# A change to a kernel

A Trainium2 kernel in raw Bass. Each change is traced through the code before it is run; then its result is given, and at the end why.

## The inputs

From the reference program:

~~~python
kernel_name = 'mk_cond_resid_d1_seqx_r2_cf21ce'
_drawn_inputs = setup_inputs
def setup_inputs(seed: int=0):
    np.random.seed(seed)
    _w = jnp.asarray
    def _rec_inputs():
        import jax
        import jax.numpy as jnp
        _rk = jax.random.key(seed)
        x = -0.0003929 + 0.9999 * jax.random.normal(jax.random.fold_in(_rk, 1), (32, 512, 512), jnp.float32)
        _lenS = 512 - jax.random.randint(jax.random.fold_in(_rk, 7), (32,), 0, max(1, 512 // 4) + 1, jnp.int32)
        _lenS2 = 512 - jax.random.randint(jax.random.fold_in(_rk, 8), (32,), 0, max(1, 512 // 4) + 1, jnp.int32)
        fside_Bx1x1024x16_0 = 0.00222621 + 0.99962 * jax.random.normal(jax.random.fold_in(_rk, 11), (32, 1, 512, 16), jnp.float32)
        cond_1024 = -0.00745576 + 0.997402 * jax.random.normal(jax.random.fold_in(_rk, 12), (32, 512), jnp.float32)
        return (x, fside_Bx1x1024x16_0, cond_1024)
    x, fside_Bx1x1024x16_0, cond_1024 = _rec_inputs()
    def _L0_cond_setup():
        import jax, jax.numpy as jnp
        import numpy as np
        B, F_, IN, OUT, R = (32, 256, 512, 512, 16)
        key = jax.random.key(seed)
        ks = jax.random.split(key, 6)
        x = jax.random.normal(ks[0], (B, F_, IN), dtype=jnp.float32)
        u = jax.random.normal(ks[1], (B, 1, OUT, R), dtype=jnp.float32)
        v = jax.random.normal(ks[2], (B, 1, IN, R), dtype=jnp.float32)
        b = jax.random.normal(ks[3], (B, 1, OUT), dtype=jnp.float32)
        lim = 1.0 / np.sqrt(IN)
        W = jax.random.uniform(ks[4], (OUT, IN), minval=-lim, maxval=lim, dtype=jnp.float32)
        fc_bias = jax.random.uniform(ks[5], (OUT,), minval=-lim, maxval=lim, dtype=jnp.float32)
        return {'x': x, 'u': u, 'v': v, 'b': b, 'W': W, 'fc_bias': fc_bias}
    _L0_cond_all = _L0_cond_setup()
    _L0_cond_in = {k: v for k, v in _L0_cond_all.items() if k in ('W', 'fc_bias')}
    del _L0_cond_all
    return {'x': x, 'fside_Bx1x1024x16_0': fside_Bx1x1024x16_0, 'cond_1024': cond_1024, 'L0_cond_W': _L0_cond_in['W'], 'L0_cond_fc_bias': _L0_cond_in['fc_bias']}
def setup_inputs(seed=0):
    import zlib
    import numpy as np
    out = dict(_drawn_inputs(seed))
    spreads = {}
    factors = {'fside_Bx1x1024x16_0': 8.0, 'L0_cond_fc_bias': 3.98}
    for name, (base, spread) in spreads.items():
        noise = np.random.default_rng([zlib.crc32(name.encode()), seed]).standard_normal(out[name].shape)
        drawn = base * np.exp(spread * noise) if base else spread * noise
        out[name] = jnp.asarray(drawn.astype(out[name].dtype))
    for name, factor in factors.items():
        out[name] = (out[name] * factor).astype(out[name].dtype)
    return out
~~~

## The kernel

This version passes the check below.

~~~python
from contextlib import ExitStack
import concourse.bass as bass
from concourse import mybir
P = 128
UNROLL = 4
def cond_residual_kernel(nc, x_t, w_t, factors, cond, fc_bias, out_t):
    fp32 = mybir.dt.float32
    fp32r = mybir.dt.float32r
    ALU = mybir.AluOpType
    ACT = mybir.ActivationFunctionType
    BATCHES, FEATURES, ROWS = x_t.shape
    CHUNKS = FEATURES // P
    GROUPS = BATCHES // UNROLL
    RANK = factors.shape[0] // UNROLL
    UPDATE_SCALE = 1.0 / (FEATURES * RANK)
    X_SLOTS = UNROLL
    SLOTS = 2
    TILES = 2
    TILE = P // TILES
    STACK_DMAS = 5 * TILES
    HALF = CHUNKS // 2
    PIECEWISE = 2
    WARM_UPS = 5
    PHASES = ((0, 1), (2, 3), (1, 0), (3, 2))
    ctx = ExitStack()
    with ctx:
        def sb(name, shape, dt):
            return ctx.enter_context(nc.sbuf_tensor(name, shape, dt))
        def ps(name, shape, dt):
            return ctx.enter_context(nc.psum_tensor(name, shape, dt))
        def sem(name):
            return ctx.enter_context(nc.semaphore(name))
        base_w = sb("base_w", [P, CHUNKS, FEATURES], fp32)
        full_w = sb("full_w", [P, CHUNKS, FEATURES], fp32)
        w_high = [sb(f"w_high{s}", [P, CHUNKS, FEATURES], fp32r) for s in range(SLOTS)]
        w_low = [sb(f"w_low{s}", [P, CHUNKS, FEATURES], fp32r) for s in range(SLOTS)]
        x_in = [sb(f"x_in{s}", [P, CHUNKS, ROWS], fp32) for s in range(X_SLOTS)]
        x_high = [sb(f"x_high{s}", [P, CHUNKS, ROWS], fp32r) for s in range(SLOTS)]
        x_low = [sb(f"x_low{s}", [P, CHUNKS, ROWS], fp32r) for s in range(SLOTS)]
        result = [sb(f"result{s}", [P, CHUNKS, ROWS], fp32) for s in range(SLOTS)]
        f_first = sb("f_first", [RANK, FEATURES], fp32)
        f_parts = sb("f_parts", [UNROLL * RANK, GROUPS, 3, FEATURES], fp32)
        f_stack = [sb(f"f_stack{s}", [P, 2, FEATURES], fp32r) for s in range(SLOTS)]
        cond_sb = sb("cond_sb", [P, BATCHES, CHUNKS], fp32)
        fc_sb = sb("fc_sb", [P, CHUNKS], fp32)
        bias = sb("bias", [P, BATCHES * CHUNKS], fp32)
        idle = sb("idle", [P, ROWS], mybir.dt.bfloat16)
        idle_gelu = sb("idle_gelu", [P, 1], fp32)
        update = ps("update", [P, CHUNKS, FEATURES], fp32)
        y = [ps(f"y{m}", [P, ROWS], fp32) for m in range(CHUNKS)]
        f_first_loaded = sem("f_first_loaded")
        f_loaded = [sem("f_loaded_group0"), sem("f_loaded_rest")]
        bias_loaded = sem("bias_loaded")
        w_loaded = [sem(f"w_loaded{c}") for c in range(CHUNKS)]
        x_first_loaded = [sem(f"x_first_loaded{c}") for c in range(CHUNKS)]
        x_loaded = [sem(f"x_loaded{s}") for s in range(X_SLOTS)]
        f_high_ready = sem("f_high_ready")
        f_low_ready = sem("f_low_ready")
        stacked = [sem(f"stacked{s}") for s in range(SLOTS)]
        bias_ready = sem("bias_ready")
        idle_zeroed = sem("idle_zeroed")
        update_ready = sem("update_ready")
        full_w_ready = sem("full_w_ready")
        w_high_ready = sem("w_high_ready")
        w_low_ready = sem("w_low_ready")
        x_high_ready = sem("x_high_ready")
        x_low_ready = sem("x_low_ready")
        half_summed = sem("half_summed")
        y_ready = sem("y_ready")
        gelu_ready = sem("gelu_ready")
        result_ready = sem("result_ready")
        stored = [sem(f"stored{s}") for s in range(SLOTS)]
        def made(b):
            if isinstance(b, int) and b < PIECEWISE:
                return CHUNKS * (b + 1)
            return CHUNKS * PIECEWISE + b - (PIECEWISE - 1)
        def piecewise(t, j):
            return isinstance(t, int) and UNROLL * t + j < PIECEWISE
        def batch_chunks(dram, b, chunks):
            return dram[bass.ds(b, 1)].rearrange("a (p c) f -> p (a c) f", c=CHUNKS)[:, chunks, :]
        def groups(engine, step):
            for j in range(UNROLL):
                step(0, j)
            with engine.Fori(1, GROUPS - 1) as t:
                for j in range(UNROLL):
                    step(t, j)
            for j in range(UNROLL):
                step(GROUPS - 1, j)
        def is_first(t, j):
            return isinstance(t, int) and t == 0 and j == 0
        def is_last(t, j):
            return isinstance(t, int) and t == GROUPS - 1 and j == UNROLL - 1
        def is_whole(t, j):
            return piecewise(t, j) or is_last(t, j)
        def half_rows(half):
            return slice(half * TILE, (half + 1) * TILE)
        def next_batch(t, j):
            return t + (j + 1) // UNROLL, (j + 1) % UNROLL
        def previous_batch(t, j):
            return (t, j - 1) if j else (t - 1, UNROLL - 1)
        block = ctx.enter_context(nc.Block())
        @block.sync
        def _(sp):
            def load_x(t, j):
                sp.dma_start(x_in[j][:, :, :],
                             batch_chunks(x_t, UNROLL * t + j, slice(0, CHUNKS))).then_inc(x_loaded[j], 16)
            def stack_factors(t, j):
                parts = f_parts[j * RANK:(j + 1) * RANK, bass.ds(t, 1), :, :].rearrange("r a h i -> r (a h) i")
                slot = j % SLOTS
                high, low = parts[:, 0:1, :], parts[:, 1:2, :]
                for copy in range(TILES):
                    row = copy * TILE
                    for g, sides, pair in ((0, slice(0, 2), high.to_broadcast([RANK, 2, FEATURES])),
                                           (1, slice(0, 2), parts[:, 0:2, :]),
                                           (2, slice(0, 1), low), (2, slice(1, 2), high),
                                           (3, slice(0, 2), low.to_broadcast([RANK, 2, FEATURES]))):
                        sp.dma_start(f_stack[slot][row + g * RANK:row + (g + 1) * RANK, sides, :].bitcast(fp32),
                                     pair).then_inc(stacked[slot], 16)
            sp.dma_start(f_first[:, :], factors[0:RANK, 0, :]).then_inc(f_first_loaded, 16)
            for c in range(CHUNKS):
                sp.dma_start(base_w[:, c, :], w_t[:, c, :]).then_inc(w_loaded[c], 16)
            load_x(0, 1)
            sp.dma_start(cond_sb[:, :, :], cond).then_inc(bias_loaded, 16)
            sp.dma_start(fc_sb[:, :], fc_bias).then_inc(bias_loaded, 16)
            sp.wait_ge(f_low_ready, 1)
            stack_factors(0, 1)
            stack_factors(0, 2)
            sp.dma_start(f_parts[:, 1:GROUPS, 2, :], factors[:, 1:GROUPS, :]).then_inc(f_loaded[1], 16)
            for j in range(2, X_SLOTS):
                load_x(0, j)
            def step(t, j):
                b = UNROLL * t + j
                last_group = isinstance(t, int) and t == GROUPS - 1
                if not (last_group and j >= UNROLL - 3):
                    t3, j3 = t + (j + 3) // UNROLL, (j + 3) % UNROLL
                    sp.wait_ge(update_ready, made(b + 1))
                    stack_factors(t3, j3)
                parts = [slice(0, HALF), slice(HALF, CHUNKS)]
                if is_last(t, j):
                    parts[1:] = [slice(m, m + 1) for m in range(HALF, CHUNKS)]
                for n, part in enumerate(parts):
                    sp.wait_ge(result_ready, 2 * b + n + 1)
                    sp.dma_start(batch_chunks(out_t, b, part),
                                 result[j % SLOTS][:, part, :]).then_inc(stored[j % SLOTS], 16)
                if j == 0 and not last_group:
                    sp.wait_ge(f_low_ready, t + 2)
                if not last_group:
                    load_x(t + 1, j)
            groups(sp, step)
            sp.wait_ge(stored[0], 2 * 16 * BATCHES // SLOTS)
            sp.wait_ge(stored[1], 2 * 16 * BATCHES // SLOTS + 16 * (HALF - 1))
        @block.scalar
        def _(act):
            def split_factors(t):
                act.wait_ge(f_loaded[0 if isinstance(t, int) and t == 0 else 1], 16)
                nc.scalar.activation(f_parts[:, bass.ds(t, 1), 0, :].bitcast(fp32r),
                                     f_parts[:, bass.ds(t, 1), 2, :], ACT.Copy).then_inc(f_high_ready, 1)
            def split_x(t, j):
                act.wait_ge(x_loaded[j], 16 * (t + 1) if j else 16 * t)
                b = UNROLL * t + j
                if not (isinstance(t, int) and b < SLOTS):
                    act.wait_ge(y_ready, CHUNKS * (b - 1))
                nc.scalar.activation(x_high[j % SLOTS][:, :, :], x_in[j][:, :, :],
                                     ACT.Copy).then_inc(x_high_ready, 1)
            def split_w(t, j):
                act.wait_ge(full_w_ready, made(UNROLL * t + j))
                nc.scalar.activation(w_high[j % SLOTS][:, :, :], full_w[:, :, :],
                                     ACT.Copy).then_inc(w_high_ready, 1)
            def high_pieces(b, c):
                if b == 0:
                    act.wait_ge(x_first_loaded[c], 16)
                else:
                    act.wait_ge(x_loaded[b], 16)
                nc.scalar.activation(x_high[b][:, c, :], x_in[b][:, c, :], ACT.Copy).then_inc(x_high_ready, 1)
                act.wait_ge(full_w_ready, CHUNKS * b + c + 1)
                nc.scalar.activation(w_high[b][:, c, :], full_w[:, c, :], ACT.Copy).then_inc(w_high_ready, 1)
            def gelu(t, j, m):
                b = UNROLL * t + j
                act.wait_ge(y_ready, CHUNKS * b + (m if is_whole(t, j) else m // TILES * TILES + 1) + 1)
                if m == 0 and not (isinstance(t, int) and b < SLOTS):
                    act.wait_ge(stored[j % SLOTS], 2 * 16 * (UNROLL // SLOTS * t + j // SLOTS))
                if m == 0 and is_first(t, j):
                    act.wait_ge(bias_ready, 1)
                nc.scalar.activation(result[j % SLOTS][:, m, :], y[m][:, :], ACT.Gelu,
                                     bias=bias[:, bass.ds(b * CHUNKS + m, 1)]).then_inc(gelu_ready, 1)
            for c in range(CHUNKS):
                act.dma_start(x_in[0][:, c, :],
                              x_t[0].rearrange("(p c) f -> p c f", c=CHUNKS)[:, c, :]).then_inc(x_first_loaded[c], 16)
                if c == 0:
                    act.dma_start(f_parts[:, 0, 2, :], factors[:, 0, :]).then_inc(f_loaded[0], 16)
            act.wait_ge(idle_zeroed, 1)
            nc.scalar.activation(idle_gelu[:, :], idle[:, 0:1], ACT.Gelu)
            for c in range(CHUNKS):
                high_pieces(0, c)
                if c == 0:
                    split_factors(0)
            def step(t, j):
                b = UNROLL * t + j
                last_group = isinstance(t, int) and t == GROUPS - 1
                tn, jn = next_batch(t, j)
                tp, jp = previous_batch(t, j)
                if not is_first(t, j) and not is_whole(tp, jp):
                    for m in range(TILES, CHUNKS):
                        gelu(tp, jp, m)
                if piecewise(tn, jn):
                    for c in range(CHUNKS // 2):
                        high_pieces(b + 1, c)
                elif not is_last(t, j):
                    split_x(tn, jn)
                    split_w(tn, jn)
                for m in range(CHUNKS if is_whole(t, j) else TILES):
                    gelu(t, j, m)
                if piecewise(tn, jn):
                    for c in range(CHUNKS // 2, CHUNKS):
                        high_pieces(b + 1, c)
                if j == 0 and not last_group:
                    split_factors(t + 1)
            groups(act, step)
        @block.vector
        def _(dve):
            def low_part(out, whole, high, ready):
                nc.vector.tensor_tensor(out, whole, high.bitcast(fp32), ALU.subtract).then_inc(ready, 1)
            def full_weights(chunks):
                nc.vector.scalar_tensor_tensor(full_w[:, chunks, :], update[:, chunks, :], UPDATE_SCALE,
                                               base_w[:, chunks, :], ALU.mult, ALU.add).then_inc(full_w_ready, 1)
            def low_factors(t):
                dve.wait_ge(f_high_ready, t + 1)
                low_part(f_parts[:, bass.ds(t, 1), 1, :].bitcast(fp32r), f_parts[:, bass.ds(t, 1), 2, :],
                         f_parts[:, bass.ds(t, 1), 0, :], f_low_ready)
            def pieces(b, c):
                n, one = CHUNKS * b + c + 1, slice(c, c + 1)
                dve.wait_ge(update_ready, n)
                if b == 0:
                    dve.wait_ge(w_loaded[c], 16)
                else:
                    dve.wait_ge(w_high_ready, n - CHUNKS)
                    dve.wait_ge(w_low_ready, n - CHUNKS)
                full_weights(one)
                dve.wait_ge(x_high_ready, n)
                low_part(x_low[b][:, one, :], x_in[b][:, one, :], x_high[b][:, one, :], x_low_ready)
                dve.wait_ge(w_high_ready, n)
                low_part(w_low[b][:, one, :], full_w[:, one, :], w_high[b][:, one, :], w_low_ready)
            for c in range(CHUNKS):
                pieces(0, c)
                if c == 0:
                    low_factors(0)
            dve.wait_ge(bias_loaded, 2 * 16)
            nc.vector.tensor_tensor(bias[:, :].rearrange("p (b m) -> p b m", m=CHUNKS), cond_sb[:, :, :],
                                    fc_sb[:, :].rearrange("p (a m) -> p a m", a=1)
                                    .to_broadcast([P, BATCHES, CHUNKS]), ALU.add).then_inc(bias_ready, 1)
            def add_x(t, j, chunks):
                dve.wait_ge(gelu_ready, CHUNKS * (UNROLL * t + j) + chunks.stop)
                part = result[j % SLOTS][:, chunks, :]
                nc.vector.tensor_tensor(part, part, x_in[j][:, chunks, :], ALU.add).then_inc(result_ready, 1)
            def finish_previous(t, j):
                if not is_first(t, j):
                    add_x(*previous_batch(t, j), slice(HALF, CHUNKS))
                if j == 1 and not (isinstance(t, int) and t == GROUPS - 1):
                    low_factors(t + 1)
            def step(t, j):
                b = UNROLL * t + j
                tn, jn = next_batch(t, j)
                slot = jn % SLOTS
                if piecewise(tn, jn):
                    for c in range(CHUNKS):
                        pieces(b + 1, c)
                elif not is_last(t, j):
                    dve.wait_ge(update_ready, made(b + 1))
                    dve.wait_ge(w_high_ready, made(b))
                    dve.wait_ge(w_low_ready, made(b))
                    full_weights(slice(0, CHUNKS))
                if not piecewise(t, j):
                    finish_previous(t, j)
                if not is_last(t, j) and not piecewise(tn, jn):
                    dve.wait_ge(x_high_ready, made(b + 1))
                    low_part(x_low[slot][:, :, :], x_in[jn][:, :, :], x_high[slot][:, :, :], x_low_ready)
                    dve.wait_ge(w_high_ready, made(b + 1))
                    low_part(w_low[slot][:, :, :], full_w[:, :, :], w_high[slot][:, :, :], w_low_ready)
                if piecewise(t, j):
                    finish_previous(t, j)
                add_x(t, j, slice(0, HALF))
            groups(dve, step)
            for m in range(HALF, CHUNKS):
                add_x(GROUPS - 1, UNROLL - 1, slice(m, m + 1))
        @block.gpsimd
        def _(pool):
            nc.gpsimd.memset(idle[:, :], 0.0).then_inc(idle_zeroed, 1)
        @block.tensor
        def _(pe):
            def high_high(slot, m, c):
                nc.tensor.matmul(y[m][:, :], w_high[slot][:, c, m * P:(m + 1) * P], x_high[slot][:, c, :],
                                 start=(c == 0), stop=False)
            def high_low(slot, m, c):
                nc.tensor.matmul(y[m][:, :], w_high[slot][:, c, m * P:(m + 1) * P], x_low[slot][:, c, :],
                                 start=False, stop=False)
            def low_high(slot, m, c):
                mm = nc.tensor.matmul(y[m][:, :], w_low[slot][:, c, m * P:(m + 1) * P], x_high[slot][:, c, :],
                                      start=False, stop=(c == CHUNKS - 1))
                if c == CHUNKS - 1:
                    mm.then_inc(y_ready, 1)
            def half_product(w, x, half, m, c, first, last):
                rows = half_rows(half)
                return nc.tensor.matmul(y[m][:, :], w[rows, c, m * P:(m + 1) * P], x[rows, c, :],
                                        start=first, stop=last)
            def halves(b, slot, phase):
                tiles = PHASES[phase]
                opens = phase < CHUNKS // TILES
                if opens:
                    pe.wait_ge(gelu_ready, CHUNKS * (b - 1) + max(tiles) + 1)
                else:
                    pe.wait_ge(half_summed, CHUNKS * (b - PIECEWISE) + max(tiles) + 1)
                for c in range(CHUNKS):
                    for half, m in enumerate(tiles):
                        half_product(w_high[slot], x_high[slot], half, m, c, opens and c == 0, False)
                    for half, m in enumerate(tiles):
                        half_product(w_high[slot], x_low[slot], half, m, c, False, False)
                if phase == 0:
                    pe.wait_ge(w_low_ready, made(b))
                for c in range(CHUNKS):
                    for half, m in enumerate(tiles):
                        mm = half_product(w_low[slot], x_high[slot], half, m, c, False,
                                          not opens and c == CHUNKS - 1)
                        if c == CHUNKS - 1:
                            mm.then_inc(half_summed if opens else y_ready, 1)
            def piece(b, c):
                n = CHUNKS * b + c + 1
                if c == CHUNKS - 1:
                    pe.wait_ge(x_low_ready, n)
                    pe.wait_ge(w_low_ready, n)
                    for m in range(CHUNKS):
                        high_high(b, m, c)
                        high_low(b, m, c)
                        low_high(b, m, c)
                    return
                pe.wait_ge(x_high_ready, n)
                pe.wait_ge(w_high_ready, n)
                for m in range(CHUNKS):
                    if b > 0 and c == 0:
                        pe.wait_ge(gelu_ready, CHUNKS * (b - 1) + m + 1)
                    high_high(b, m, c)
                pe.wait_ge(x_low_ready, n)
                for m in range(CHUNKS):
                    high_low(b, m, c)
                pe.wait_ge(w_low_ready, n)
                for m in range(CHUNKS):
                    low_high(b, m, c)
            def first_update(c):
                nc.tensor.matmul(update[:, c, :], f_first[:, c * P:(c + 1) * P], f_first[:, :],
                                 start=True, stop=True).then_inc(update_ready, 1)
            def rank_update(t, j):
                slot = j % SLOTS
                b = UNROLL * t + j
                uses = UNROLL // SLOTS * t + (j // SLOTS + 1 if slot else j // SLOTS)
                pe.wait_ge(stacked[slot], 16 * STACK_DMAS * uses)
                pe.wait_ge(full_w_ready, made(b - 1))
                for c in range(CHUNKS):
                    rows = half_rows(c % TILES)
                    mm = nc.tensor.matmul(update[:, c, :], f_stack[slot][rows, 0, c * P:(c + 1) * P],
                                          f_stack[slot][rows, 1, :], start=True, stop=True)
                    if piecewise(t, j) or c == CHUNKS - 1:
                        mm.then_inc(update_ready, 1)
            pe.wait_ge(idle_zeroed, 1)
            for _ in range(WARM_UPS):
                nc.tensor.matmul(y[0][:, :], idle[:, 0:P], idle[:, :], start=True, stop=True)
            pe.wait_ge(f_first_loaded, 16)
            for c in range(CHUNKS - 1):
                first_update(c)
            for c in range(CHUNKS):
                if c == 1:
                    first_update(CHUNKS - 1)
                if c == CHUNKS // 2:
                    rank_update(0, 1)
                piece(0, c)
            def step(t, j):
                b = UNROLL * t + j
                slot = j % SLOTS
                if is_first(t, j):
                    return
                if piecewise(t, j):
                    for c in range(CHUNKS):
                        if c == CHUNKS // 2:
                            rank_update(*next_batch(t, j))
                        piece(b, c)
                    return
                if not is_last(t, j):
                    rank_update(*next_batch(t, j))
                pe.wait_ge(w_high_ready, made(b))
                pe.wait_ge(x_low_ready, made(b))
                if not is_last(t, j):
                    for phase in range(CHUNKS):
                        halves(b, slot, phase)
                    return
                for m in range(CHUNKS):
                    pe.wait_ge(gelu_ready, CHUNKS * (b - 1) + m + 1)
                    for c in range(CHUNKS):
                        high_high(slot, m, c)
                        high_low(slot, m, c)
                    if m == 0:
                        pe.wait_ge(w_low_ready, made(b))
                    for c in range(CHUNKS):
                        low_high(slot, m, c)
            groups(pe, step)
def kernel(x, fside_Bx1x1024x16_0, cond_1024, L0_cond_W, L0_cond_fc_bias):
    import numpy as np
    import concourse.bacc as bacc
    from concourse import mybir as _mybir
    from concourse.bass_utils import run_bass_kernel_spmd
    x = np.asarray(x)
    batches, rows, features = x.shape
    chunks = features // P
    rank = fside_Bx1x1024x16_0.shape[-1]
    x_t = np.ascontiguousarray(x.transpose(0, 2, 1))
    w_t = np.ascontiguousarray(np.asarray(L0_cond_W).reshape(P, chunks, P, chunks).transpose(2, 3, 1, 0)
                               .reshape(P, chunks, features))
    factors = np.asarray(fside_Bx1x1024x16_0).reshape(batches // UNROLL, UNROLL, P, chunks, rank)
    factors = np.ascontiguousarray(factors.transpose(1, 4, 0, 3, 2).reshape(UNROLL * rank, batches // UNROLL, features))
    cond = np.ascontiguousarray(np.asarray(cond_1024).reshape(batches, P, chunks).transpose(1, 0, 2))
    fc_bias = np.ascontiguousarray(np.asarray(L0_cond_fc_bias).reshape(P, chunks))
    nc = bacc.Bacc("TRN2", target_bir_lowering=False, num_devices=1)
    arrays = {"x_t": x_t, "w_t": w_t, "factors": factors, "cond": cond, "fc_bias": fc_bias}
    args = [nc.dram_tensor(name, a.shape, _mybir.dt.from_np(a.dtype), kind="ExternalInput").ap()
            for name, a in arrays.items()]
    out_t = nc.dram_tensor("out_t", x_t.shape, _mybir.dt.float32, kind="ExternalOutput").ap()
    cond_residual_kernel(nc, *args, out_t)
    got = run_bass_kernel_spmd(nc, [arrays], core_ids=[0])
    return np.ascontiguousarray(got.results[0]["out_t"].transpose(0, 2, 1))
~~~

## The check

Each version is built for the chip and then run in the instruction-level simulator with its race detector on. The run must end, and the outputs must be finite and agree with the reference within bounds. A version can fail by a data race, a semaphore race, a deadlock, NaN or inf, wrong values, a read of memory that it has not written, or a refusal by the build. The simulator fills memory that was never written with NaN and refuses most reads of bytes that still belong to an earlier tile.

## Change 1, to the kernel above

~~~diff
--- before.py
+++ after.py
@@ -3,21 +3,23 @@
 from concourse import mybir
 P = 128
 UNROLL = 4
-def cond_residual_kernel(nc, x_t, w_t, factors, cond, fc_bias, out_t):
+def cond_residual_kernel(nc, x_t, w_t, first_factors, factors, cond, fc_bias, out_t):
     fp32 = mybir.dt.float32
     fp32r = mybir.dt.float32r
+    int32 = mybir.dt.int32
     ALU = mybir.AluOpType
     ACT = mybir.ActivationFunctionType
     BATCHES, FEATURES, ROWS = x_t.shape
     CHUNKS = FEATURES // P
     GROUPS = BATCHES // UNROLL
-    RANK = factors.shape[0] // UNROLL
+    RANK = factors.shape[1]
+    FIRST_ROWS = first_factors.shape[0]
+    COPIES = P // RANK
     UPDATE_SCALE = 1.0 / (FEATURES * RANK)
     X_SLOTS = UNROLL
     SLOTS = 2
     TILES = 2
     TILE = P // TILES
-    STACK_DMAS = 5 * TILES
     HALF = CHUNKS // 2
     PIECEWISE = 2
     WARM_UPS = 5
@@ -38,8 +40,12 @@
         x_high = [sb(f"x_high{s}", [P, CHUNKS, ROWS], fp32r) for s in range(SLOTS)]
         x_low = [sb(f"x_low{s}", [P, CHUNKS, ROWS], fp32r) for s in range(SLOTS)]
         result = [sb(f"result{s}", [P, CHUNKS, ROWS], fp32) for s in range(SLOTS)]
-        f_first = sb("f_first", [RANK, FEATURES], fp32)
-        f_parts = sb("f_parts", [UNROLL * RANK, GROUPS, 3, FEATURES], fp32)
+        f_first = sb("f_first", [P, FEATURES], fp32)
+        f_raw = [sb(f"f_raw{s}", [P, FEATURES], fp32) for s in range(UNROLL)]
+        f_high = [sb(f"f_high{s}", [P, FEATURES], fp32r) for s in range(SLOTS)]
+        rows = sb("rows", [P, 1], int32)
+        row_bit = sb("row_bit", [P, 2], int32)
+        low_rows = sb("low_rows", [P, 2], fp32)
         f_stack = [sb(f"f_stack{s}", [P, 2, FEATURES], fp32r) for s in range(SLOTS)]
         cond_sb = sb("cond_sb", [P, BATCHES, CHUNKS], fp32)
         fc_sb = sb("fc_sb", [P, CHUNKS], fp32)
@@ -49,14 +55,15 @@
         update = ps("update", [P, CHUNKS, FEATURES], fp32)
         y = [ps(f"y{m}", [P, ROWS], fp32) for m in range(CHUNKS)]
         f_first_loaded = sem("f_first_loaded")
-        f_loaded = [sem("f_loaded_group0"), sem("f_loaded_rest")]
+        f_first_zeroed = sem("f_first_zeroed")
+        f_loaded = [sem(f"f_loaded{s}") for s in range(UNROLL)]
+        rows_numbered = sem("rows_numbered")
         bias_loaded = sem("bias_loaded")
         w_loaded = [sem(f"w_loaded{c}") for c in range(CHUNKS)]
         x_first_loaded = [sem(f"x_first_loaded{c}") for c in range(CHUNKS)]
         x_loaded = [sem(f"x_loaded{s}") for s in range(X_SLOTS)]
         f_high_ready = sem("f_high_ready")
-        f_low_ready = sem("f_low_ready")
-        stacked = [sem(f"stacked{s}") for s in range(SLOTS)]
+        stack_ready = sem("stack_ready")
         bias_ready = sem("bias_ready")
         idle_zeroed = sem("idle_zeroed")
         update_ready = sem("update_ready")
@@ -98,43 +105,35 @@
             return t + (j + 1) // UNROLL, (j + 1) % UNROLL
         def previous_batch(t, j):
             return (t, j - 1) if j else (t - 1, UNROLL - 1)
+        def stacked_in(t, j):
+            return t + (j + 2) // UNROLL, (j + 2) % UNROLL
+        def has_stack(t, j):
+            return not (isinstance(t, int) and t == GROUPS - 1 and j >= UNROLL - 2)
         block = ctx.enter_context(nc.Block())
         @block.sync
         def _(sp):
             def load_x(t, j):
                 sp.dma_start(x_in[j][:, :, :],
                              batch_chunks(x_t, UNROLL * t + j, slice(0, CHUNKS))).then_inc(x_loaded[j], 16)
-            def stack_factors(t, j):
-                parts = f_parts[j * RANK:(j + 1) * RANK, bass.ds(t, 1), :, :].rearrange("r a h i -> r (a h) i")
-                slot = j % SLOTS
-                high, low = parts[:, 0:1, :], parts[:, 1:2, :]
-                for copy in range(TILES):
-                    row = copy * TILE
-                    for g, sides, pair in ((0, slice(0, 2), high.to_broadcast([RANK, 2, FEATURES])),
-                                           (1, slice(0, 2), parts[:, 0:2, :]),
-                                           (2, slice(0, 1), low), (2, slice(1, 2), high),
-                                           (3, slice(0, 2), low.to_broadcast([RANK, 2, FEATURES]))):
-                        sp.dma_start(f_stack[slot][row + g * RANK:row + (g + 1) * RANK, sides, :].bitcast(fp32),
-                                     pair).then_inc(stacked[slot], 16)
-            sp.dma_start(f_first[:, :], factors[0:RANK, 0, :]).then_inc(f_first_loaded, 16)
-            for c in range(CHUNKS):
-                sp.dma_start(base_w[:, c, :], w_t[:, c, :]).then_inc(w_loaded[c], 16)
+            def load_factors(t, j):
+                sp.dma_start(f_raw[j][:, :],
+                             factors[bass.ds(UNROLL * t + j, 1)].to_broadcast([COPIES, RANK, FEATURES])
+                             ).then_inc(f_loaded[j], 16)
+            sp.dma_start(f_first[0:FIRST_ROWS, :], first_factors).then_inc(f_first_loaded, 16)
+            for c in range(CHUNKS):
+                sp.dma_start(base_w[:, c, :], w_t[c]).then_inc(w_loaded[c], 16)
+                if c == 1:
+                    load_factors(0, 1)
             load_x(0, 1)
             sp.dma_start(cond_sb[:, :, :], cond).then_inc(bias_loaded, 16)
             sp.dma_start(fc_sb[:, :], fc_bias).then_inc(bias_loaded, 16)
-            sp.wait_ge(f_low_ready, 1)
-            stack_factors(0, 1)
-            stack_factors(0, 2)
-            sp.dma_start(f_parts[:, 1:GROUPS, 2, :], factors[:, 1:GROUPS, :]).then_inc(f_loaded[1], 16)
-            for j in range(2, X_SLOTS):
-                load_x(0, j)
+            load_factors(0, 2)
+            load_x(0, 2)
+            load_factors(0, 3)
+            load_x(0, 3)
             def step(t, j):
                 b = UNROLL * t + j
                 last_group = isinstance(t, int) and t == GROUPS - 1
-                if not (last_group and j >= UNROLL - 3):
-                    t3, j3 = t + (j + 3) // UNROLL, (j + 3) % UNROLL
-                    sp.wait_ge(update_ready, made(b + 1))
-                    stack_factors(t3, j3)
                 parts = [slice(0, HALF), slice(HALF, CHUNKS)]
                 if is_last(t, j):
                     parts[1:] = [slice(m, m + 1) for m in range(HALF, CHUNKS)]
@@ -142,19 +141,22 @@
                     sp.wait_ge(result_ready, 2 * b + n + 1)
                     sp.dma_start(batch_chunks(out_t, b, part),
                                  result[j % SLOTS][:, part, :]).then_inc(stored[j % SLOTS], 16)
-                if j == 0 and not last_group:
-                    sp.wait_ge(f_low_ready, t + 2)
                 if not last_group:
                     load_x(t + 1, j)
+                    if not is_first(t, j):
+                        sp.wait_ge(stack_ready, 2 * b)
+                    load_factors(t + 1, j)
             groups(sp, step)
             sp.wait_ge(stored[0], 2 * 16 * BATCHES // SLOTS)
             sp.wait_ge(stored[1], 2 * 16 * BATCHES // SLOTS + 16 * (HALF - 1))
         @block.scalar
         def _(act):
-            def split_factors(t):
-                act.wait_ge(f_loaded[0 if isinstance(t, int) and t == 0 else 1], 16)
-                nc.scalar.activation(f_parts[:, bass.ds(t, 1), 0, :].bitcast(fp32r),
-                                     f_parts[:, bass.ds(t, 1), 2, :], ACT.Copy).then_inc(f_high_ready, 1)
+            def high_factors(t, j):
+                b = UNROLL * t + j
+                act.wait_ge(f_loaded[j], 16 * (t + 1) if j else 16 * t)
+                if not (isinstance(t, int) and b < SLOTS + 1):
+                    act.wait_ge(stack_ready, 2 * (b - SLOTS))
+                nc.scalar.activation(f_high[j % SLOTS][:, :], f_raw[j][:, :], ACT.Copy).then_inc(f_high_ready, 1)
             def split_x(t, j):
                 act.wait_ge(x_loaded[j], 16 * (t + 1) if j else 16 * t)
                 b = UNROLL * t + j
@@ -186,14 +188,12 @@
             for c in range(CHUNKS):
                 act.dma_start(x_in[0][:, c, :],
                               x_t[0].rearrange("(p c) f -> p c f", c=CHUNKS)[:, c, :]).then_inc(x_first_loaded[c], 16)
-                if c == 0:
-                    act.dma_start(f_parts[:, 0, 2, :], factors[:, 0, :]).then_inc(f_loaded[0], 16)
             act.wait_ge(idle_zeroed, 1)
             nc.scalar.activation(idle_gelu[:, :], idle[:, 0:1], ACT.Gelu)
             for c in range(CHUNKS):
                 high_pieces(0, c)
-                if c == 0:
-                    split_factors(0)
+                if c == 1:
+                    high_factors(0, 1)
             def step(t, j):
                 b = UNROLL * t + j
                 last_group = isinstance(t, int) and t == GROUPS - 1
@@ -208,13 +208,15 @@
                 elif not is_last(t, j):
                     split_x(tn, jn)
                     split_w(tn, jn)
+                    if not piecewise(t, j) and has_stack(t, j):
+                        high_factors(*stacked_in(t, j))
                 for m in range(CHUNKS if is_whole(t, j) else TILES):
                     gelu(t, j, m)
                 if piecewise(tn, jn):
                     for c in range(CHUNKS // 2, CHUNKS):
                         high_pieces(b + 1, c)
-                if j == 0 and not last_group:
-                    split_factors(t + 1)
+                if piecewise(t, j):
+                    high_factors(*stacked_in(t, j))
             groups(act, step)
         @block.vector
         def _(dve):
@@ -223,10 +225,16 @@
             def full_weights(chunks):
                 nc.vector.scalar_tensor_tensor(full_w[:, chunks, :], update[:, chunks, :], UPDATE_SCALE,
                                                base_w[:, chunks, :], ALU.mult, ALU.add).then_inc(full_w_ready, 1)
-            def low_factors(t):
-                dve.wait_ge(f_high_ready, t + 1)
-                low_part(f_parts[:, bass.ds(t, 1), 1, :].bitcast(fp32r), f_parts[:, bass.ds(t, 1), 2, :],
-                         f_parts[:, bass.ds(t, 1), 0, :], f_low_ready)
+            def stack_factors(t, j):
+                b = UNROLL * t + j
+                slot = j % SLOTS
+                dve.wait_ge(f_high_ready, b)
+                if not (isinstance(t, int) and b < SLOTS + 1):
+                    dve.wait_ge(update_ready, made(b - SLOTS))
+                for side in range(2):
+                    nc.vector.scalar_tensor_tensor(f_stack[slot][:, side, :], f_high[slot][:, :].bitcast(fp32),
+                                                   low_rows[:, side:side + 1], f_raw[j][:, :], ALU.mult,
+                                                   ALU.add).then_inc(stack_ready, 1)
             def pieces(b, c):
                 n, one = CHUNKS * b + c + 1, slice(c, c + 1)
                 dve.wait_ge(update_ready, n)
@@ -240,10 +248,16 @@
                 low_part(x_low[b][:, one, :], x_in[b][:, one, :], x_high[b][:, one, :], x_low_ready)
                 dve.wait_ge(w_high_ready, n)
                 low_part(w_low[b][:, one, :], full_w[:, one, :], w_high[b][:, one, :], w_low_ready)
+            nc.vector.memset(f_first[FIRST_ROWS:2 * FIRST_ROWS, :], 0.0).then_inc(f_first_zeroed, 1)
+            nc.vector.memset(f_first[2 * FIRST_ROWS:P, :], 0.0).then_inc(f_first_zeroed, 1)
+            dve.wait_ge(rows_numbered, 1)
+            for side, bit in ((0, 2 * RANK), (1, RANK)):
+                nc.vector.tensor_scalar(row_bit[:, side:side + 1], rows[:, :], bit, None, ALU.bitwise_and)
+                nc.vector.tensor_scalar(low_rows[:, side:side + 1], row_bit[:, side:side + 1], -1.0 / bit, None, ALU.mult)
             for c in range(CHUNKS):
                 pieces(0, c)
-                if c == 0:
-                    low_factors(0)
+                if c == 1:
+                    stack_factors(0, 1)
             dve.wait_ge(bias_loaded, 2 * 16)
             nc.vector.tensor_tensor(bias[:, :].rearrange("p (b m) -> p b m", m=CHUNKS), cond_sb[:, :, :],
                                     fc_sb[:, :].rearrange("p (a m) -> p a m", a=1)
@@ -255,8 +269,6 @@
             def finish_previous(t, j):
                 if not is_first(t, j):
                     add_x(*previous_batch(t, j), slice(HALF, CHUNKS))
-                if j == 1 and not (isinstance(t, int) and t == GROUPS - 1):
-                    low_factors(t + 1)
             def step(t, j):
                 b = UNROLL * t + j
                 tn, jn = next_batch(t, j)
@@ -276,6 +288,8 @@
                     low_part(x_low[slot][:, :, :], x_in[jn][:, :, :], x_high[slot][:, :, :], x_low_ready)
                     dve.wait_ge(w_high_ready, made(b + 1))
                     low_part(w_low[slot][:, :, :], full_w[:, :, :], w_high[slot][:, :, :], w_low_ready)
+                if has_stack(t, j):
+                    stack_factors(*stacked_in(t, j))
                 if piecewise(t, j):
                     finish_previous(t, j)
                 add_x(t, j, slice(0, HALF))
@@ -285,6 +299,7 @@
         @block.gpsimd
         def _(pool):
             nc.gpsimd.memset(idle[:, :], 0.0).then_inc(idle_zeroed, 1)
+            nc.gpsimd.iota(rows[:, :], [[0, 1]], base=0, channel_multiplier=1).then_inc(rows_numbered, 1)
         @block.tensor
         def _(pe):
             def high_high(slot, m, c):
@@ -350,10 +365,12 @@
             def rank_update(t, j):
                 slot = j % SLOTS
                 b = UNROLL * t + j
-                uses = UNROLL // SLOTS * t + (j // SLOTS + 1 if slot else j // SLOTS)
-                pe.wait_ge(stacked[slot], 16 * STACK_DMAS * uses)
-                pe.wait_ge(full_w_ready, made(b - 1))
+                pe.wait_ge(stack_ready, 2 * b)
+                if not piecewise(t, j):
+                    pe.wait_ge(full_w_ready, made(b - 1))
                 for c in range(CHUNKS):
+                    if piecewise(t, j):
+                        pe.wait_ge(full_w_ready, made(b - 2) + c + 1)
                     rows = half_rows(c % TILES)
                     mm = nc.tensor.matmul(update[:, c, :], f_stack[slot][rows, 0, c * P:(c + 1) * P],
                                           f_stack[slot][rows, 1, :], start=True, stop=True)
@@ -362,12 +379,11 @@
             pe.wait_ge(idle_zeroed, 1)
             for _ in range(WARM_UPS):
                 nc.tensor.matmul(y[0][:, :], idle[:, 0:P], idle[:, :], start=True, stop=True)
+            pe.wait_ge(f_first_zeroed, 2)
             pe.wait_ge(f_first_loaded, 16)
-            for c in range(CHUNKS - 1):
+            for c in range(CHUNKS):
                 first_update(c)
             for c in range(CHUNKS):
-                if c == 1:
-                    first_update(CHUNKS - 1)
                 if c == CHUNKS // 2:
                     rank_update(0, 1)
                 piece(0, c)
@@ -410,14 +426,16 @@
     chunks = features // P
     rank = fside_Bx1x1024x16_0.shape[-1]
     x_t = np.ascontiguousarray(x.transpose(0, 2, 1))
-    w_t = np.ascontiguousarray(np.asarray(L0_cond_W).reshape(P, chunks, P, chunks).transpose(2, 3, 1, 0)
-                               .reshape(P, chunks, features))
-    factors = np.asarray(fside_Bx1x1024x16_0).reshape(batches // UNROLL, UNROLL, P, chunks, rank)
-    factors = np.ascontiguousarray(factors.transpose(1, 4, 0, 3, 2).reshape(UNROLL * rank, batches // UNROLL, features))
+    w_t = np.ascontiguousarray(np.asarray(L0_cond_W).reshape(P, chunks, P, chunks).transpose(3, 2, 1, 0)
+                               .reshape(chunks, P, features))
+    factors = np.asarray(fside_Bx1x1024x16_0).reshape(batches, P, chunks, rank)
+    factors = np.ascontiguousarray(factors.transpose(0, 3, 2, 1).reshape(batches, rank, features))
+    first_factors = np.zeros((2 * rank, features), factors.dtype)
+    first_factors[:rank] = factors[0]
     cond = np.ascontiguousarray(np.asarray(cond_1024).reshape(batches, P, chunks).transpose(1, 0, 2))
     fc_bias = np.ascontiguousarray(np.asarray(L0_cond_fc_bias).reshape(P, chunks))
     nc = bacc.Bacc("TRN2", target_bir_lowering=False, num_devices=1)
-    arrays = {"x_t": x_t, "w_t": w_t, "factors": factors, "cond": cond, "fc_bias": fc_bias}
+    arrays = {"x_t": x_t, "w_t": w_t, "first_factors": first_factors, "factors": factors, "cond": cond, "fc_bias": fc_bias}
     args = [nc.dram_tensor(name, a.shape, _mybir.dt.from_np(a.dtype), kind="ExternalInput").ap()
             for name, a in arrays.items()]
     out_t = nc.dram_tensor("out_t", x_t.shape, _mybir.dt.float32, kind="ExternalOutput").ap()
~~~

### Trace

**Step 1. The hunks in order.**
- Signature and constants: `first_factors` is new, `RANK = factors.shape[1]` = 16, `FIRST_ROWS` = 32, `COPIES` = 8, and `STACK_DMAS` goes.
- SBUF: `f_parts` goes. `f_raw` x4, `f_high` x2, `rows`, `row_bit` and `low_rows` come, and `f_first` grows to 128 partitions.
- Semaphores: `f_first_zeroed`, four `f_loaded`, `rows_numbered` and `stack_ready` come; `f_low_ready` and `stacked` go.
- SP: the stacking DMAs and their waits go, and `load_factors` comes.
- ACT: `high_factors` replaces `split_factors`.
- DVE: `stack_factors` replaces `low_factors`. Two memsets and four small `tensor_scalar` instructions are added.
- Pool: an `iota` into `rows`.
- PE: `rank_update` waits on `stack_ready`, per chunk on `full_w_ready` for the piecewise batch, and all four first updates run together.
- Host: layouts of `w_t`, `factors` and `first_factors`.

**Step 2. Space and host layouts.** `f_parts` took 8*3*512*4 = 49152 bytes per partition. The new `f_raw` and `f_high` take 6*2048 = 12288, so the total falls. `w_t` is now (chunks, P, features), and `w_t[c]` is what `w_t[:, c, :]` was. `first_factors` is 32x512 with batch 0 in rows 0..15 and zeros below.

**Step 3. `f_first`.** The DMA writes rows 0..31 and the memsets write 32..63 and 64..127. Is every row of the K=128 matmul written and ordered? PE holds `f_first_zeroed >= 2` and `f_first_loaded >= 16` before `first_update`, which closes it. The zero rows add nothing.

**Step 4. The factor load.** `factors[bass.ds(UNROLL * t + j, 1)].to_broadcast([COPIES, RANK, FEATURES])` names 8*16*512 elements and `f_raw[j][:, :]` names 128*512, in the same order. The counts match, though the ranks of the shapes differ. Whether the builder accepts that is not shown. The source may repeat; each destination element is named once.

**Step 5. Values in the stack.** Side 0 uses bit 32, side 1 bit 16. For p = 0..15 both multipliers are zero and the fp32r output is the rounded raw value. For p = 16..31 side 1 is raw - high. For 32..47 side 0 is low. For 48..63 both are low. The pattern repeats at 64. All four products appear in each 64-row half, so the formula holds if `low_rows` is right.

**Step 6. The four instructions that make `low_rows`.** Iteration side 0 issues `nc.vector.tensor_scalar(row_bit[:, side:side + 1], rows[:, :], bit, None, ALU.bitwise_and)`, then at once `nc.vector.tensor_scalar(low_rows[:, side:side + 1], row_bit[:, side:side + 1], -1.0 / bit, None, ALU.mult)`. The second reads the 4 bytes per partition that the first writes. Neither has a `then_inc`, and no wait stands between them.

Does queue order on VectorE order the write before the read? The Trainium skill's VectorE page says it does not: the pipeline flush after each instruction is no data-visibility fence. It reports stale data measured for a small result consumed by the next instruction, and it names a semaphore as one cure. Side 1 repeats the pair on column 1.

The earlier wait `dve.wait_ge(rows_numbered, 1)` orders only `rows`. The surrounding code shows how own-engine hazards are handled: before `full_weights` overwrites `full_w`, DVE waits on its own `w_low_ready`, incremented by its own earlier read. The `full_w` to `w_low` path passes through ACT and `w_high_ready`. The `row_bit` pair has nothing comparable. It is an unordered write and read on every schedule.

**Step 7. `low_rows` into `stack_factors(0, 1)`.** The read comes after `pieces(0, 0)` and `pieces(0, 1)`. Inside them DVE increments `full_w_ready`, ACT answers with `w_high_ready`, and DVE waits for it. Those later completions stand between the write and this use, so this distance is far less exposed than the adjacent pair.

**Step 8. `stack_ready` and `f_high_ready` counts.** Stack 1 leaves `stack_ready` at 2. DVE step 0 makes stack 2 (4), step 1 stack 3 (6), step 2 stack 4 (8). Hence `2 * b` in `rank_update` is exact. ACT makes high 1 in its prologue, 2 and 3 at the ends of steps 0 and 1, and 4 in step 2; `f_high_ready >= b` matches. In the last group `has_stack` allows j = 0, 1, giving batches 30 and 31; j = 2, 3 stop on both engines.

**Step 9. Slot reuse.** High 3 overwrites slot 1 after `stack_ready >= 2`, which is stack 1 done. Stack 3 waits `update_ready >= made(1)` = 8, which is `rank_update` 1 done. A middle trip t = 3, j = 2 makes batch 16 and waits `made(14)` = 21, the count after `rank_update` 14. `load_factors(t + 1, j)` waits `stack_ready >= 2 * b`, so the last reader of `f_raw[j]` is done. At b = 0 `f_raw[0]` has no reader. `f_loaded[0]` first reaches 16 for batch 4, matching `16 * t` with t = 1.

**Step 10. Deadlock.** PE's `rank_update(0, 1)` sits before `piece(0, 2)`. It needs `stack_ready` 2, then `full_w_ready` 1..4. DVE `pieces(0, 2)` and `pieces(0, 3)` need `update_ready` 3 and 4, already given by the four first updates, and ACT pieces that need no PE result. `rank_update(0, 2)` needs stack 2, behind `pieces(1, 3)` and ACT's high 2; ACT first needs the gelus of batch 0, whose matmuls are already issued. For batch 3, high 3 follows the gelus of batch 1, and PE finishes `piece(1, 3)` without it. In steady state, high b+2 needs a load issued after batch b-2 is summed in DVE step b-1, one step earlier. No cycle appears.

**Step 11. PSUM update banks.** Piecewise chunk c waits `made(-1) + c + 1` = c + 1, which is the DVE read of that chunk. Chunks are 2 KiB each, so PE on chunk 0 and DVE on chunk 2 use different banks. Batch 2 waits `made(1)` = 8.

**Step 12. Weighing.** The handshakes close. Step 6 does not: `row_bit` is written and read by adjacent VectorE instructions with no semaphore, early in the program and on every run. A race detector should report it before any output exists. The residual doubts are whether the detector counts same-engine order as enough, and the DMA shape in step 4. The forecast is a data race on `row_bit`.

Verdict before the run: it fails with a data race (chance of passing: 10 in 100).

### Result

The version failed with a data race.

~~~text
RaceCondition: Single-core race (core 0)
READ(row_bit) without proper synchronization with prior op WRITE(row_bit) which is DVE instruction #3, but this READ is only synchronized with DVE instructions through #0.
Prior Instruction I-655 : DVE TensorScalarPtr wait:S[rows_numbered]>=1 out=[dt.int32@row_bit_set:[[2, 128], [1, 1]]] in=[dt.int32@rows_set:[[1, 128], [1, 1]], 32] op0=AluOpType.bitwise_and reverse0=False op1=AluOpType.bypass reverse1=False apply_transpose=False is_tensor_scalar_addr=False is_scalar_tensor_tensor=False is_tensor_tensor_scan=False negate_second_output=False 
Current Instruction I-656 : DVE TensorScalarPtr out=[dt.float32@low_rows_set:[[2, 128], [1, 1]]] in=[dt.int32@row_bit_set:[[2, 128], [1, 1]], -0.03125] op0=AluOpType.mult reverse0=False op1=AluOpType.bypass reverse1=False apply_transpose=False is_tensor_scalar_addr=False is_scalar_tensor_tensor=False is_tensor_tensor_scan=False negate_second_output=False 
~~~

## Trying a fix

Step 6 found this fault. The message's prior write is I-655, DVE instruction #3, the side 0 `bitwise_and` into `row_bit`; its read is I-656, the multiply by -0.03125, synchronized only through #0. The side 1 pair has the same gap, and `low_rows` needs its own completion too.

~~~diff
--- before.py
+++ after.py
@@ -59,4 +59,5 @@
         f_loaded = [sem(f"f_loaded{s}") for s in range(UNROLL)]
         rows_numbered = sem("rows_numbered")
+        low_rows_ready = sem("low_rows_ready")
         bias_loaded = sem("bias_loaded")
         w_loaded = [sem(f"w_loaded{c}") for c in range(CHUNKS)]
@@ -253,6 +254,10 @@
             dve.wait_ge(rows_numbered, 1)
             for side, bit in ((0, 2 * RANK), (1, RANK)):
-                nc.vector.tensor_scalar(row_bit[:, side:side + 1], rows[:, :], bit, None, ALU.bitwise_and)
-                nc.vector.tensor_scalar(low_rows[:, side:side + 1], row_bit[:, side:side + 1], -1.0 / bit, None, ALU.mult)
+                nc.vector.tensor_scalar(row_bit[:, side:side + 1], rows[:, :], bit, None,
+                                        ALU.bitwise_and).then_inc(low_rows_ready, 1)
+                dve.wait_ge(low_rows_ready, 2 * side + 1)
+                nc.vector.tensor_scalar(low_rows[:, side:side + 1], row_bit[:, side:side + 1], -1.0 / bit, None,
+                                        ALU.mult).then_inc(low_rows_ready, 1)
+            dve.wait_ge(low_rows_ready, 4)
             for c in range(CHUNKS):
                 pieces(0, c)
~~~

Each multiply now waits for the count its own `bitwise_and` completes: 1 for side 0, 3 for side 1. The wait for 4 covers both columns of `low_rows` before `stack_factors`. All four increments come from earlier VectorE instructions, so these waits cannot deadlock. What remains is anything the early stop hid: the element order of the factor load, the rounding into `f_stack`, or another handshake. The counts recheck cleanly, so a pass is likely. Chance of passing: 85 in 100.

The patched version passed the check.

The pass confirms that the race is gone and that nothing it had hidden fails the check; the patched version was not run on a chip. The patch cures the fault and keeps the change. It adds some order beyond that: the wait for 3 also waits for side 0's multiply. The cause's "`low_rows` needs its own completion too" is not shown: the round trip in step 7 already lies between, and no run left out the wait for 4.

## Why change 1 failed

The deciding rule is in the Trainium skill's VectorE page: the flush after a VectorE instruction does not make a same-engine read-after-write safe. The detector applies that rule. `dve.wait_ge(rows_numbered, 1)` orders only Pool's `rows`.

Before the change no such pair stood here. The low factors took their high part from ACT behind `f_high_ready`.

A chip would be exposed too, since the page reports stale reads measured between adjacent VectorE instructions, and a stale `row_bit` would give wrong multipliers. This exact pair was not run on a chip.

The trace in hindsight. The forecast was right, and by the real cause. Step 6 decided it, and the message prints the pair that it named.

The deciding values hold on a recount: 49152 and 12288 bytes in step 2, `made(14)` = 21 and `made(1)` = 8 in step 9, and batches 30 and 31 in step 8.

Two doubts left open in step 12 are settled. The detector does not take same-engine order as enough for these two VectorE instructions. The builder accepts the `to_broadcast` load of step 4, since the failing version reached the simulator, and the patched version keeps that line and gives values within bounds. In its run the check found no fault in the counts and waits of steps 8 to 11.

To carry over. When a change makes one VectorE instruction read what an earlier one wrote, look for a semaphore wait before the read that covers the completion of the write, directly or by way of another engine. Queue order on VectorE does not supply that order.
